# A change to a kernel

A Trainium2 kernel in raw Bass. Each change is traced through the code before it is run; then its result is given, and at the end why.

## The inputs

From the reference program:

~~~python
kernel_name = 'mk_flamingo_gated_d1_seqx_r4_2e12b6'
~~~

The reference program's inputs, by name, type and shape:

~~~text
x: float32 [2, 512, 256]
ctx_1024: float32 [2, 1024, 256]
mask_BxSxS2_bk1: bool [2, 512, 1024]
g_xattn: float32 [1]
g_ffn: float32 [1]
L0_xattn_Wq: float32 [256, 1024]
L0_xattn_Wk: float32 [256, 1024]
L0_xattn_Wv: float32 [256, 1024]
L0_xattn_Wo: float32 [1024, 256]
L0_xattn_bo: float32 [256]
L0_ffn_Wg: float32 [256, 8]
L0_ffn_bg: float32 [8]
L0_ffn_W1: float32 [8, 256, 256]
L0_ffn_b1: float32 [8, 256]
L0_ffn_W2: float32 [8, 256, 256]
L0_ffn_b2: float32 [8, 256]
~~~

## The kernel

This version passes the check below. Parts that the changes do not touch are left out, as marked.

~~~python
from contextlib import ExitStack
import math
import concourse.bass as bass
from concourse import mybir
ALU = mybir.AluOpType
ACT = mybir.ActivationFunctionType
AX = mybir.AxisListType
F32 = mybir.dt.float32
BF16 = mybir.dt.bfloat16
I32 = mybir.dt.int32
U8 = mybir.dt.uint8
U16 = mybir.dt.uint16
P = 128
# ... lines 14 to 57 left out
        self.earlier = part("earlier", [P, qt, e])
# ... lines 59 to 64 left out
def flamingo_kernel(nc, x, ctx_in, mask, g_xattn, g_ffn, wq, wk, wv, wo, bo, wg, bg, w1, b1, w2, b2, out):
    B, N, D = x.shape
    S = ctx_in.shape[1]
    INNER = wq.shape[1]
    DH = 64
    H = INNER // DH
    E, _, I = w1.shape
# ... lines 72 to 74 left out
    DC = D // P
    IC = I // P
    QT = N // P
    TT = B * QT
    T = B * N
# ... lines 80 to 85 left out
    WK = WB * KB
    M = INNER // P
    PER = 2 * M
    KU = M // 2
# ... lines 90 to 99 left out
    with ExitStack() as stack:
        def sb(name, shape, dt=F32):
            return stack.enter_context(nc.sbuf_tensor(name, shape, dt))
        def sem(name):
            return stack.enter_context(nc.semaphore(name))
        wq_sb = sb("wq_sb", [P, DC, INNER])
        wk_sb = sb("wk_sb", [P, DC, INNER])
        wv_sb = sb("wv_sb", [P, DC, INNER])
        wo_sb = sb("wo_sb", [P, M, D])
        b1T = sb("b1T", [P, IC, E])
        b2_sb = sb("b2_sb", [P, E, D])
        wg_sb = sb("wg_sb", [P, DC, E])
# ... lines 112 to 118 left out
        ident = sb("ident", [P, P])
        ones = sb("ones", [P, P])
        before = sb("before", [P, P])
# ... lines 122 to 131 left out
        xnT = sb("xnT", [P, DC, T])
        q_sb = sb("q_sb", [P, B, M, N])
        w1_sb = q_sb[:, 0].rearrange("p m n -> p (m n)").rearrange("p (e c i) -> p e c i", e=E, c=DC)
# ... lines 135 to 155 left out
        ctxT = sb("ctxT", [P, DC, CK])
        k_sb = sb("k_sb", [P, M, CK])
# ... lines 158 to 161 left out
        xn = pT[:].rearrange("p a h k n -> p (a h k n)").rearrange("p (t d) -> p t d", d=D)
# ... lines 163 to 174 left out
        oT = sb("oT", [P, B + 1, M, N])
        o_flat = oT[:].rearrange("p s m n -> p (s m n)")
        w2_sb = o_flat[:, B * M * N:].rearrange("p (e c d) -> p e c d", e=E, c=IC)
        xn2 = wq_sb[:].rearrange("p c n -> p (c n)").rearrange("p (t d) -> p t d", d=D)
# ... lines 179 to 193 left out
        srow = [o_flat[:, b * E * RW:(b + 1) * E * RW].rearrange("p (t r) -> p t r", r=RW) for b in range(B + 1)]
        sxn = [wk_sb[:].rearrange("p c n -> p (c n)").rearrange("p (t d) -> p t d", d=D),
               xnT[:].rearrange("p c n -> p (c n)").rearrange("p (t d) -> p t d", d=D)]
        sxn.append(sxn[0])
        ffn = k_sb[:].rearrange("p m k -> p (m k)").rearrange("p (b s n) -> p b s n", b=4, s=2)
        sxT, h_sb, hT = (ffn[:, i] for i in range(3))
        s_bank = [stack.enter_context(nc.psum_tensor(f"s_bank{i}", [P, 2, 512], F32)) for i in range(2)]
        t_bank = stack.enter_context(nc.psum_tensor("t_bank", [P, 2, 512], F32))
        o_bank = stack.enter_context(nc.psum_tensor("o_bank", [P, 2, 512], F32))
        bank = [pair[:, i] for pair in (s_bank[0], s_bank[1], t_bank, o_bank) for i in range(2)]
        s_x = [None] + [sem(f"s_x{b}") for b in range(1, B)]
        s_x_tile = [sem(f"s_x_tile{q}") for q in range(QT)]
        s_wq = [sem(f"s_wq{half}") for half in range(2)]
        s_mask = [sem(f"s_mask{b}") for b in range(B)]
        s_wk = sem("s_wk")
        s_wv = sem("s_wv")
        s_small = sem("s_small")
        ident_ready = sem("ident_ready")
        pool_step = sem("pool_step")
        route_const = sem("route_const")
        var_ready = sem("var_ready")
        first_var = sem("first_var")
        first_std = sem("first_std")
        std_ready = sem("std_ready")
        ln_ready = sem("ln_ready")
# ... lines 219 to 225 stand in the diff
        gate_ready = sem("gate_ready")
        xb_ready = sem("xb_ready")
        s_first_ctx = [sem(f"s_first_ctx{b}") for b in range(B)]
        visits_listed = sem("visits_listed")
        first = Visit(sem, "first")
        later = Visit(sem, "later")
        visit_done = sem("visit_done")
        merge_arg = sem("merge_arg")
        merge_exp = sem("merge_exp")
        merge_step = sem("merge_step")
        merge_w = sem("merge_w")
        merge_ps = sem("merge_ps")
        merged = sem("merged")
        attn_done = sem("attn_done")
        s_wo = sem("s_wo")
        s_w1 = sem("s_w1")
        s_w2 = sem("s_w2")
        q_ps = sem("q_ps")
        q_even = sem("q_even")
        q_odd = sem("q_odd")
        wo_ready = sem("wo_ready")
        x2_ready = sem("x2_ready")
        xn2_ready = sem("xn2_ready")
        xt2_ps = sem("xt2_ps")
        xt2_sb = sem("xt2_sb")
        logit_ps = sem("logit_ps")
        count_ready = sem("count_ready")
        rank_ps = sem("rank_ps")
        place_ready = sem("place_ready")
        table_ready = sem("table_ready")
        s_empty = sem("s_empty")
        s_b1 = sem("s_b1")
        s_b2 = sem("s_b2")
        b1_ps = sem("b1_ps")
        b1_ready = sem("b1_ready")
        rank_taken = sem("rank_taken")
        s_sorted = sem("s_sorted")
        over_ready = sem("over_ready")
        over_listed = sem("over_listed")
        experts = [Experts(sem, name, loads) for name, loads in (("first", 1), ("second", E), ("over", 1))]
        b2_ready = sem("b2_ready")
        empty_ready = sem("empty_ready")
        s_out = sem("s_out")
        left_zero = sem("left_zero")
        head_rows = [slice(r * DH, (r + 1) * DH) for r in range(2)]
# ... lines 271 to 276 stand in the diff
            return k_sb[:, 2 * u - 2:2 * u, :].rearrange("p m k -> p (m k)"), bank[u % 4]
        def v_dst(v):
            half = INNER // 512
            return v_sb[:, v // half, (v % half) * 512:(v % half + 1) * 512], bank[4 + v]
        WIDE = P
        LEFT = WK - WIDE
        JOBS = M
        HALF = N // 2
        def unit_of(u):
            job, a = u // 2, u % 2
            return 2 * (job // 2) + a, job % 2
        pT_flat = pT[:].rearrange("p a h k n -> p (a h k n)")
        wide_pT = pT_flat[:, 0:4 * HALF].rearrange("p (a h n) -> p a h n", a=2, h=2)
        left_pT = pT_flat[:, 4 * HALF:5 * HALF]
        left_probs = pT_flat[:, 5 * HALF:7 * HALF].rearrange("p (s i r) -> p s i r", s=PB // 2, i=2)
        window_probs = probs[:].rearrange("p s i h k -> p s (i h k)")[:, :, 0:6 * WIDE]
        def window_part(u, i, h):
            at = 3 * WIDE * i + WK * h
            return window_probs[:, u % PB, at:at + WK]
        def window_wide(u):
            return window_probs[:, u % PB, :].rearrange("p (n k) -> p n k", n=4)[:, :, 0:WIDE]
        def window_left(u):
            return window_probs[:, u % PB, :].rearrange("p (i k) -> p i k", i=2)[:, :, WIDE:2 * WK - WIDE]\
                .rearrange("p i (h k) -> p i h k", h=2)
        wide_keys = (slice(0, WIDE), slice(LEFT, WK))
        left_keys = (slice(WIDE, WK), slice(0, LEFT))
# ... lines 303 to 307 left out
        left_rows = [slice(s * LEFT, (s + 1) * LEFT) for s in range(4)]
# ... lines 309 to 314 left out
        def _(sp):
# ... lines 316 to 321 left out
            def load_wq(half):
                cols = slice(half * INNER // 2, (half + 1) * INNER // 2)
                sp.dma_start(wq_sb[:, :, cols], wq.rearrange("(c p) n -> p c n", p=P)[:, :, cols]).then_inc(s_wq[half], 16)
# ... lines 325 to 423 left out
        def _(pool):
            nc.gpsimd.memset(ident[:], 0.0).then_inc(pool_step, 1)
# ... lines 426 to 430 left out
            nc.gpsimd.affine_select(out=ident[:], in_=ident[:], compare_op=ALU.not_equal, fill=1.0, base=0,
# ... lines 432 to 457 left out
            pool.wait_ge(ln_ready, TT)
# ... lines 459 to 557 left out
                            pool.nop()
                with pool.Else():
                    pool.nop()
                pool.wait_ge(s_out, 16 * B * E)
            chunk_expert = pool.alloc_register("pool_expert")
            pool.wait_ge(visit_ready, 1)
            with pool.If(pool.value_load(one_each[0:1, 1:2], min_val=0, max_val=1) > 0):
                rest(True)
            with pool.Else():
                rest(False)
        @block.scalar
        def _(act):
            act.dma_start(gate_in[:, 0:1], g_xattn.unsqueeze(0).broadcast_to([P, 1])).then_inc(s_small, 16)
            act.dma_start(gate_in[:, 1:2], g_ffn.unsqueeze(0).broadcast_to([P, 1])).then_inc(s_small, 16)
            act.wait_ge(ident_ready, E + 3)
            nc.scalar.activation(warm[:], eps[:], ACT.Sqrt)
            def std1(b):
                act.wait_ge(var_ready, b + 1)
                nc.scalar.activation(std[:, b * QT:(b + 1) * QT],
                                     rows[:, b * QT:(b + 1) * QT, VAR:VAR + 1].rearrange("p t o -> p (t o)"), ACT.Sqrt,
                                     bias=eps[:]).then_inc(std_ready, 1)
            def std2(tt):
                act.wait_ge(var_ready, B + tt + 1)
                nc.scalar.activation(std[:, tt:tt + 1], rows[:, tt, VAR:VAR + 1], ACT.Sqrt,
                                     bias=eps[:]).then_inc(std_ready, 1)
            def take_xt2(tt):
# ... lines 584 to 594 stand in the diff
            act.dma_start(wg_sb[:], wg.rearrange("(c p) e -> p c e", p=P)).then_inc(s_small, 16)
            done = act.alloc_register("act_done")
            act.reg_mov(done, 0)
            left = act.alloc_register("act_left")
            def take_q(b, m):
                act.wait_ge(q_ps, b * M + m + 1)
                nc.scalar.copy(q_sb[:, b, m, :], bank[m % 4]).then_inc(q_odd if m % 2 else q_even, 1)
            def take_exp(S, g, u, sums, tiles=(0, 1)):
                m, j = u // 2, u % 2
                for i in tiles:
                    act.wait_ge(S.negm_ready, 4 * g + (4 * u + 2 * i + 2))
                    for h in range(2):
                        at = (slice(None), 2 * j + i, slice(2 * m + h, 2 * m + h + 1))
                        last = nc.scalar.activation(probs[:, u % PB, i, h, :], probs[:, u % PB, i, h, :], ACT.Exp,
                                                    bias=sums[0][at], scale=-1.0, accum_out=sums[1][at])
                if i == 1:
                    last.then_inc(S.probs_ready, 1)
            def take_pT(S, g, u):
                act.wait_ge(S.ptrans_ready, g * 2 + (2 * u + 1))
                if u >= 2:
                    act.wait_ge(S.o_ready, g + (u - 1))
                nc.scalar.copy(pT[:, u % 2, 0].rearrange("p t n -> p (t n)"), bank[4]).then_inc(S.pT_act, 1)
            def take_o(S, g, u, slot):
                act.wait_ge(S.o_ready, g + (u + 1))
                nc.scalar.copy(*o_dst(slot, u)).then_inc(S.o_act, 1)
            def take_ctxT(S, n):
                act.wait_ge(S.ctxT_ps, n + (2 if S is later else 1))
                nc.scalar.copy(ctxT[:].rearrange("p c k -> p (c k)"), bank[0]).then_inc(S.ctxT_ready, 1)
            def take_window_ctxT(b):
                act.wait_ge(first.ctxT_ps, b + 1)
                nc.scalar.copy(ctxT[:, :, 0:WK], bank[0].rearrange("p (c k) -> p c k", c=DC)[:, :, 0:WK])\
                    .then_inc(first.ctxT_ready, 1)
            def window_exp(b, u):
                m, j = unit_of(u)
                for i in range(2):
                    act.wait_ge(first.negm_ready, 4 * b * PER + (4 * u + 2 * i + 2))
                    for h in range(2):
                        at = (slice(None), 2 * j + i, slice(2 * m + h, 2 * m + h + 1))
                        last = nc.scalar.activation(window_part(u, i, h), window_part(u, i, h), ACT.Exp,
                                                    bias=negm_run[at], scale=-1.0, accum_out=l_run[at])
                last.then_inc(first.probs_ready, 1)
            def job_pT_wide(b, job):
# ... lines 637 to 639 left out
                nc.scalar.copy(wide_pT[:, 1].rearrange("p h n -> p (h n)"), bank[5]).then_inc(first.pT_act, 1)
            def attend_window(b, fill, also):
                for u in range(0, KU, 2):
                    act.wait_ge(first.k_ps, b * KU + (u + 1))
                    nc.scalar.copy(*window_k_dst(u + 1)).then_inc(first.k_act, 1)
                    also(f"k{u}")
                act.wait_ge(first.v_ps, b * 3 + 1)
                nc.scalar.copy(*window_v_dst(0)).then_inc(first.v_act, 1)
# ... lines 648 to 650 left out
                nc.scalar.copy(*left_v_dst(0))
                nc.scalar.copy(*left_v_dst(1)).then_inc(first.v_act, 1)
# ... lines 653 to 661 left out
            def attend(S, n, slot, sums, fill, also):
                g = n * PER
                for u in range(0, KU, 2):
                    act.wait_ge(S.k_ps, n * KU + (u + 1))
                    nc.scalar.copy(*k_dst(u + 1)).then_inc(S.k_act, 1)
                    also(f"k{u}")
                for u in range(AHEAD):
                    take_exp(S, g, u, sums)
                    act.wait_ge(S.v_ps, n * VU + (2 * u + 1))
                    nc.scalar.copy(*v_dst(V_ORDER[2 * u])).then_inc(S.v_act, 1)
# ... lines 672 to 701 left out
                        attend(later, n, B, (negm, lsum), no_fill, no_fill)
                        act.wait_ge(merge_arg, n + 1)
                        nc.scalar.activation(w_old[:], w_old[:], ACT.Exp)
                        nc.scalar.activation(w_new[:], w_new[:], ACT.Exp).then_inc(merge_exp, 1)
                        act.reg_add(done, done, 1)
                        act.reg_add(left, left, -1)
                    with act.Else():
                        act.nop()
            def take_sxT(X, p):
                act.wait_ge(X.sxT_ps, p + 1)
                if p >= 2:
                    act.wait_ge(X.hT_ps, p - 1)
                nc.scalar.copy(sxT[:, p % 2, :], bank[p % 2][:, 0:D]).then_inc(X.sxT_ready, 1)
            def gelu(X, p, bias):
                act.wait_ge(X.hT_ps, p + 1)
                if p >= 2:
                    act.wait_ge(X.y_ps, p - 1)
                for ic in range(IC):
                    at = slice(ic * P, (ic + 1) * P)
                    last = nc.scalar.activation(hT[:, p % 2, at], hT_bank(p)[:, at], ACT.Gelu, bias=bias(ic))
                last.then_inc(X.hT_ready, 1)
            def expert_bias(e):
                return lambda ic: b1T[:, ic, e:e + 1]
            def rest(later_too):
                act.wait_ge(left_zero, 1)
                if later_too:
# ... lines 728 to 736 stand in the diff
                        std2(0)
                        std2(1)
                        take_xt2(0)
                        std2(2)
                        take_xt2(1)
                        if later_too:
                            take_ctxT(first, b)
                        else:
                            take_window_ctxT(b)
                        take_xt2(2)
                        std2(QT - 1)
                    also = no_fill if b == 0 else first_batch_xt2
                    if later_too:
                        attend(first, b, b, (negm_run, l_run), (lambda k: take_q(1, 2 * k)) if b == 0 else no_fill, also)
                        later_visits(b)
                    else:
                        attend_window(b, (lambda k: take_q(1, 2 * k)) if b == 0 else first_chunks, also)
                if later_too:
                    first_chunks(0)
                act.wait_ge(b1_ready, 1)
                for e in range(2):
                    gelu(experts[0], e, expert_bias(e))
                nc.scalar.activation(warm[:], eps[:], ACT.Sqrt)
                std2(QT)
                std2(QT + 1)
# ... lines 762 to 780 left out
                with act.If(act.value_load(over_any[0:1, 0:1], min_val=0, max_val=1) > 0):
                    act.wait_ge(over_listed, 1)
                    used = act.value_load(over_used[0:1, 0:1], min_val=0, max_val=NV)
                    for k in range(NV):
                        with act.If(used > k):
# ... lines 786 to 789 left out
                            nc.scalar.copy(h_sb[:, 0, :], bank[4][:, 0:I]).then_inc(experts[2].h_ready, 1)
# ... lines 791 to 807 left out
        def _(dve):
# ... lines 809 to 814 left out
            def variance(tiles):
                for t in tiles:
                    last = nc.vector.bn_stats(stats[:, t, :], x_sb[:, t, :])
                then(last)
                for t in tiles:
                    last = nc.vector.bn_aggr(rows[:, t, MEAN:MEAN + 2], stats[:, t, :])
                last.then_inc(var_ready, 1)
            def norm(a, z, dst, ready):
# ... lines 823 to 825 left out
                for t in range(a, z):
                    nc.vector.tensor_scalar(dst[:, t, :], x_sb[:, t, :], rows[:, t, MEAN:MEAN + 1],
                                            rows[:, t, RSTD:RSTD + 1], ALU.subtract, ALU.mult).then_inc(ready, 1)
            def take_q(b, m):
                dve.wait_ge(q_ps, b * M + m + 1)
                nc.vector.tensor_copy(q_sb[:, b, m, :], bank[m % 4]).then_inc(q_odd, 1)
            def any_visible(b):
                tiles_b = slice(b * QT, (b + 1) * QT)
# ... lines 834 to 868 left out
                    last = nc.vector.tensor_tensor(visit_cmp[:, b, 0:NC, :],
                                                   visited[:, b].unsqueeze(1).broadcast_to([1, NC, NC]),
                                                   e_before[0:1, 1:NC + 1, 0:NC], ALU.mult)
                then(last)
                then(nc.vector.tensor_reduce(visit_cum[:], visit_cmp[:, :, 0:NC, :], AX.X, ALU.add))
                for b in range(B):
                    nc.vector.tensor_tensor(visit_cmp[:, b, :, 0:NC - 1],
                                            visit_cum[:, b, 0:NC - 1].unsqueeze(1).broadcast_to([1, NC + 1, NC - 1]),
                                            tile_no[:, 0:NC + 1].unsqueeze(2).broadcast_to([1, NC + 1, NC - 1]),
                                            ALU.is_le)
                then(nc.vector.tensor_copy(visit[:, :, 0:1], visit_cum[:, :, NC - 1:NC]))
                then(nc.vector.tensor_reduce(visit_no[:], visit_cmp[:, :, :, 0:NC - 1], AX.X, ALU.add))
                nc.vector.tensor_copy(visit[:, :, 1:NC + 2], visit_no[:]).then_inc(visits_listed, 1)
                dve.wait_ge(visits_listed, 1)
            def first_variance(t):
                dve.wait_ge(s_x_tile[t], 16)
                then(nc.vector.bn_stats(stats[:, t, :], x_sb[:, t, :]))
                nc.vector.bn_aggr(rows[:, t, MEAN:MEAN + 2], stats[:, t, :]).then_inc(first_var, 1)
            def first_norm(t):
                dve.wait_ge(first_std, t + 1)
                then(nc.vector.reciprocal(rows[:, t, RSTD:RSTD + 1], std[:, t:t + 1]))
                nc.vector.tensor_scalar(xn[:, t, :], x_sb[:, t, :], rows[:, t, MEAN:MEAN + 1], rows[:, t, RSTD:RSTD + 1],
                                        ALU.subtract, ALU.mult).then_inc(ln_ready, 1)
            first_variance(0)
            for t in range(1, QT):
                first_variance(t)
# ... lines 895 to 902 stand in the diff
            dve.wait_ge(b1_ps, 1)
            nc.vector.tensor_copy(b1T[:].rearrange("p c e -> p (c e)"), bank[7][:, 0:IC * E]).then_inc(b1_ready, 1)
            dve.wait_ge(s_x[1], 16)
            variance(range(QT, TT))
            norm(QT, TT, xn, ln_ready)
            for m in range(5, M, 2):
                take_q(0, m)
            done = dve.alloc_register("dve_done")
            dve.reg_mov(done, 0)
            left = dve.alloc_register("dve_left")
            def route_logits(b):
                R = routes[b]
                shape = [P, QT, E]
                logits = bank[5][:, 0:QT * E].rearrange("p (t e) -> p t e", e=E)
                dve.wait_ge(logit_ps, b + 1)
                then(nc.vector.tensor_reduce(R.lmax[:], logits, AX.X, ALU.max))
                then(nc.vector.tensor_tensor(R.ismax[:], logits, R.lmax[:].unsqueeze(2).broadcast_to(shape),
                                             ALU.is_equal))
                then(nc.vector.tensor_tensor(R.ismax[:], R.ismax[:], first_w[:].unsqueeze(1).broadcast_to(shape),
                                             ALU.mult))
                then(nc.vector.tensor_reduce(R.lmax[:], R.ismax[:], AX.X, ALU.max))
                then(nc.vector.tensor_tensor(R.onehot[:], R.ismax[:], R.lmax[:].unsqueeze(2).broadcast_to(shape),
                                             ALU.is_equal))
                nc.vector.tensor_reduce(R.count[:], R.onehot[:].rearrange("p t e -> p e t"), AX.X, ALU.add)\
                    .then_inc(count_ready, 1)
            def route_earlier(b):
# ... lines 929 to 997 left out
            def take_max(S, g, u, low, tiles=(0, 1)):
                m, j = u // 2, u % 2
                if tiles[0] == 0:
# ... lines 1001 to 1005 left out
                for i in tiles:
# ... lines 1007 to 1045 left out
            def job_pT_rest(b, job):
                for part, (dst, src) in enumerate(((wide_pT[:, 0].rearrange("p h n -> p (h n)"), bank[4]),
# ... lines 1048 to 1051 left out
                    nc.vector.tensor_copy(dst, src).then_inc(first.pT_dve, 1)
# ... lines 1053 to 1148 left out
            def first_batch_straight(where):
                route_first_batch(where)
                if where == M - 2:
                    first_rows(range(2))
                elif where == M - 1:
                    first_rows(range(3, 6))
            def later_visits(b):
                dve.reg_mov(left, dve.value_load(visit[0:1, b, 0:1], min_val=1, max_val=NC))
                dve.reg_add(left, left, -1)
                with dve.Fori(0, NC - 1) as i:
                    with dve.If(dve.snap(left) > 0):
# ... lines 1160 to 1185 left out
                        dve.wait_ge(first.o_act, (b + 1) * M)
                        dve.wait_ge(first.o_dve, (b + 1) * M)
                        dve.wait_ge(later.o_act, (k + 1) * M)
                        dve.wait_ge(later.o_dve, (k + 1) * M)
                        for m in range(M):
                            if m + 1 < M:
                                if m >= 1:
                                    dve.wait_ge(merge_ps, k * M + m)
                                widen(m + 1)
                            dve.wait_ge(merge_ps, k * M + (m + 1))
# ... lines 1196 to 1198 left out
                            dve.wait_ge(merged, k * M + (m + 1))
# ... lines 1200 to 1248 left out
                with dve.If(dve.value_load(over_any[0:1, 0:1], min_val=0, max_val=1) > 0):
                    over_table()
                    used = dve.value_load(over_used[0:1, 0:1], min_val=0, max_val=NV)
                    for k in range(NV):
                        with dve.If(used > k):
                            dve.wait_ge(experts[2].s_rows[0], 16 * (k + 1))
                            norm_chunk(2, k)
                            take_y(2, k)
                        with dve.Else():
                            dve.nop()
                with dve.Else():
                    dve.nop()
            one = dve.value_load(one_each[0:1, 0:1], min_val=0, max_val=1)
            so_far = steps[0], stds[0]
            with dve.If(one > 0):
                rest(False)
            steps[0], stds[0] = so_far
            with dve.Else():
                rest(True)
        @block.tensor
        def _(pe):
            pe.sem_inc(later.ctxT_ps, 1)
            def keep_busy(count):
                for _ in range(count):
                    nc.tensor.matmul(bank[0][:, 0:P], ones[:], ones[:], start=True, stop=True)
# ... lines 1274 to 1280 stand in the diff
                        last = nc.tensor.transpose(bank[4 + c][:, i * P:(i + 1) * P],
# ... lines 1282 to 1295 stand in the diff
            def project_tile(tt):
                b, q = tt // QT, tt % QT
                if q == 1:
                    pe.wait_ge(first.o_dve, (b + 1) * M)
                elif q >= 2:
                    pe.wait_ge(x2_ready, tt - 1)
                for m in range(M):
                    last = nc.tensor.matmul(bank[6 + tt % 2][:, 0:D], oT[:, b, m, q * P:(q + 1) * P], wo_sb[:, m, :],
                                            start=(m == 0), stop=(m == M - 1))
                last.then_inc(wo_ready, 1)
            def xn2_transposes(tt):
                pe.wait_ge(xn2_ready, tt + 1)
                if tt >= 1:
                    pe.wait_ge(xt2_sb, tt)
                for c in range(DC):
                    last = nc.tensor.transpose(xt2_bank(tt)[:, c * P:(c + 1) * P], xn2[:, tt, c * P:(c + 1) * P],
                                               ident[:])
                last.then_inc(xt2_ps, 1)
            def tile_logits(tt):
                pe.wait_ge(xt2_sb, tt + 1)
                at = slice((tt % QT) * E, (tt % QT + 1) * E)
                for c in range(DC):
                    nc.tensor.matmul(bank[5][:, at], xnT[:, c, tt * P:(tt + 1) * P], wg_sb[:, c, :], start=(c == 0), stop=False)
                last = nc.tensor.matmul(bank[5][:, at], ones[0:1, :], bg_sb[0:1, :], start=False, stop=True)
                if tt % QT == QT - 1:
                    last.then_inc(logit_ps, 1)
            def ranks(b):
                pe.wait_ge(route_const, 1)
                pe.wait_ge(count_ready, b + 1)
                nc.tensor.matmul(bank[5][:, 64:64 + E], before[:], routes[b].count[:], start=True, stop=True)
                nc.tensor.matmul(bank[5][:, 64 + E:64 + 2 * E], ones[:], routes[b].count[:], start=True, stop=True)\
                    .then_inc(rank_ps, 1)
            def project_q(b, m):
                if m >= 4:
                    pe.wait_ge(q_odd if m % 2 else q_even, b * KU + m // 2 - 1)
                elif b > 0:
                    pe.wait_ge(first.negm_ready, 4 * (b * PER - 1 + m // 2))
                if b == 0 and m == M // 2:
                    pe.wait_ge(s_wq[1], 16)
# ... lines 1335 to 1342 stand in the diff
            def context(S, n, b):
                if S is first:
                    pe.wait_ge(s_first_ctx[b], 16)
                else:
                    pe.wait_ge(S.s_ctx, n * 16 + 16)
                pe.wait_ge(q_even, (b + 1) * KU - 1)
                for c in range(DC):
                    for t in range(KT):
                        last = nc.tensor.transpose(bank[0][:, c * CK + t * P:c * CK + (t + 1) * P],
                                                   ctx_sb[:, b, t, c * P:(c + 1) * P], ident[:])
                last.then_inc(S.ctxT_ps, 1)
            def window_context(b):
                pe.wait_ge(s_first_ctx[b], 32)
                pe.wait_ge(q_even, (b + 1) * KU - 1)
                for c in range(DC):
                    nc.tensor.transpose(bank[0][:, c * CK:c * CK + WIDE], ctx_sb[:, b, 0, c * P:(c + 1) * P], ident[:])
                    last = nc.tensor.transpose(bank[0][:, c * CK + WIDE:c * CK + WK], ctx_sb[0:LEFT, b, 1, c * P:(c + 1) * P],
                                               ident[0:LEFT, 0:LEFT])
                last.then_inc(first.ctxT_ps, 1)
            def attend_window(b, fill, also):
                g = b * PER
                def scores(u):
                    m, j = unit_of(u)
                    if u >= 2:
                        pe.wait_ge(first.negm_ready, 4 * g + 4 * (u - 1))
                    for i in range(2):
# ... lines 1369 to 1374 left out
                def transposes(job):
                    if job >= 1:
                        pe.wait_ge(first.pT_dve, b * PER + 2 * job)
                    for a in range(2):
# ... lines 1379 to 1382 left out
                        for i in range(2):
                            for h in range(2):
                                last = nc.tensor.transpose(bank[4 + a][:, h * HALF + i * P:h * HALF + (i + 1) * P],
                                                           window_wide(u)[:, 2 * i + h, :], ident[:])
# ... lines 1387 to 1390 left out
                    for i in range(2):
                        last = nc.tensor.transpose(bank[7][:, HALF + i * P:HALF + (i + 1) * P], left_probs[:, job % 2, i, :],
                                                   ident[:])
                    last.then_inc(first.ptrans_ready, 1)
                def values(job):
# ... lines 1396 to 1402 left out
                    for a in range(2):
                        if a == 1:
                            pe.wait_ge(first.pT_act, b * JOBS + (job + 1))
                        for h in range(2):
                            at = h * M + 2 * quad + a
                            last = nc.tensor.matmul(o_bank[head_rows[h], a, 0:HALF], v_sb[:, 0, at * DH:(at + 1) * DH],
                                                    wide_pT[:, a, h, :], start=False, stop=True)
                    last.then_inc(first.o_ready, 1)
                def project_v(v):
                    for c in range(DC):
                        if v < 2:
                            by_head = wv_sb[:, c, :].rearrange("p (m h d) -> p h m d", h=2, d=DH)
                            last = nc.tensor.matmul(window_v_dst(v)[1], ctxT[:, c, wide_keys[v]], by_head[:, v],
                                                    start=(c == 0), stop=(c == DC - 1))
                        else:
                            by_slot = wv_sb[:, c, :].rearrange("p (g s d) -> p s g d", s=4, d=DH)
                            for s in range(4):
                                last = nc.tensor.matmul(bank[7][left_rows[s], 0:256], ctxT[:, c, left_keys[s % 2]], by_slot[:, s],
                                                        start=(c == 0), stop=(c == DC - 1))
                    last.then_inc(first.v_ps, 1)
                pe.wait_ge(s_wk, 16)
                pe.wait_ge(q_even, (b + 1) * KU)
                pe.wait_ge(q_odd, (b + 1) * KU)
                pe.wait_ge(first.ctxT_ready, b + 1)
                for u in range(1, 1 + KU):
                    for i in range(2):
                        m = 2 * u - 2 + i
                        for c in range(DC):
                            last = nc.tensor.matmul(bank[u % 4][:, i * CK:i * CK + WK],
                                                    wk_sb[:, c, m * P:(m + 1) * P], ctxT[:, c, 0:WK],
                                                    start=(c == 0), stop=(c == DC - 1))
# ... lines 1434 to 1440 stand in the diff
                project_v(0)
                pe.wait_ge(first.k_act, b * 2 + 2)
                pe.wait_ge(first.k_dve, b * 2 + 2)
                scores(0)
                scores(1)
                also("v0")
                project_v(1)
                project_v(2)
                also("v1")
                for job in range(JOBS):
                    if job + 1 < JOBS:
                        scores(2 * job + 2)
                        scores(2 * job + 3)
                    elif b == 0:
                        fill(0)
                    if job == 0:
                        pe.wait_ge(first.v_act, b * 2 + 2)
                        pe.wait_ge(first.v_dve, b * 2 + 2)
                    else:
                        values(job - 1)
                    if job + 1 == JOBS and b > 0:
                        fill(0)
                    transposes(job)
                fill(1)
                values(JOBS - 1)
                fill(2)
                fill(3)
            def attend(S, n, b, fill, also):
# ... lines 1469 to 1480 left out
                def transposes(u):
# ... lines 1482 to 1485 left out
                    for h in range(2):
                        for t in range(KT):
                            for i in range(2):
                                last = nc.tensor.transpose(bank[4 + h][:, t * CK + i * P:t * CK + (i + 1) * P],
                                                           probs[:, u % PB, i, h, t * P:(t + 1) * P], ident[:])
                        last.then_inc(S.ptrans_ready, 1)
                def values(u):
# ... lines 1493 to 1495 left out
                    if u >= 2:
                        pe.wait_ge(S.o_dve if u % 2 else S.o_act, n * M + u // 2)
                    for t in range(KT):
                        for h in range(2):
                            last = nc.tensor.matmul(bank[6 + u % 2][h * DH:(h + 1) * DH, 0:CK],
                                                    v_sb[:, t, (2 * m + h) * DH:(2 * m + h + 1) * DH],
                                                    pT[:, u % 2, h, t, :], start=(t == 0), stop=(t == KT - 1))
                    last.then_inc(S.o_ready, 1)
                def project_v(v):
                    t, half = v // (INNER // 512), v % (INNER // 512)
                    for c in range(DC):
                        last = nc.tensor.matmul(bank[4 + v], ctxT[:, c, t * P:(t + 1) * P],
                                                wv_sb[:, c, half * 512:(half + 1) * 512],
                                                start=(c == 0), stop=(c == DC - 1))
                    last.then_inc(S.v_ps, 1)
                pe.wait_ge(s_wk, 16)
                pe.wait_ge(q_even, (b + 1) * KU)
                pe.wait_ge(q_odd, (b + 1) * KU)
                pe.wait_ge(S.ctxT_ready, n + 1)
                for u in range(1, 1 + KU):
                    for i in range(2):
                        m = 2 * u - 2 + i
                        for c in range(DC):
                            last = nc.tensor.matmul(bank[u % 4][:, i * CK:(i + 1) * CK],
                                                    wk_sb[:, c, m * P:(m + 1) * P], ctxT[:, c, :],
                                                    start=(c == 0), stop=(c == DC - 1))
# ... lines 1522 to 1528 stand in the diff
                project_v(V_ORDER[0])
                pe.wait_ge(S.k_act, n * 2 + 2)
                pe.wait_ge(S.k_dve, n * 2 + 2)
                scores(0)
                also("v0")
                project_v(V_ORDER[1])
                scores(1)
                project_v(V_ORDER[2])
                also("v1")
                project_v(V_ORDER[3])
                for u in range(PER):
                    if u + AHEAD < PER:
                        scores(u + AHEAD)
                    else:
                        fill(u + AHEAD - PER)
                    if u == 0:
                        pe.wait_ge(S.v_act, n * 2 + 2)
                        pe.wait_ge(S.v_dve, n * 2 + 2)
                    if u >= 1:
                        values(u - 1)
                    transposes(u)
                fill(2)
                values(PER - 1)
                fill(3)
            def next_q(k):
                for m in (2 * k, 2 * k + 1):
                    project_q(1, m)
            def no_fill(k):
                pass
            def first_batch_logits(where):
                if where == "k1":
                    tile_logits(2)
                elif where == "k2":
                    xn2_transposes(3)
                elif where == "k3":
                    tile_logits(3)
                elif where == "v0":
                    ranks(0)
                elif where == "v1":
                    pe.wait_ge(rank_taken, 2)
            def before_projection(b, later_too):
                pe.wait_ge(s_wo, 16)
                if later_too:
                    pe.wait_ge(attn_done, b + 1)
                    pe.wait_ge(first.o_act, (b + 1) * M)
                else:
# ... lines 1575 to 1581 stand in the diff
                    for ic in range(IC):
                        last = nc.tensor.transpose(bank[7][:, ic * E:(ic + 1) * E], b1_rows[:, ic * P:(ic + 1) * P],
                                                   ident[0:E, 0:E])
                    last.then_inc(b1_ps, 1)
            def chunk_transposes(g, p):
                X = experts[g]
                pe.wait_ge(X.sxn_ready, p + 1)
                if p >= 2:
                    pe.wait_ge(X.sxT_ready, p - 1)
                for c in range(DC):
                    last = nc.tensor.transpose(bank[p % 2][:, c * P:(c + 1) * P], sxn[g][:, p, c * P:(c + 1) * P], ident[:])
                last.then_inc(X.sxT_ps, 1)
            def hidden(g, e):
                X = experts[g]
                pe.wait_ge(X.sxT_ready, e + 1)
                if e >= 2:
                    pe.wait_ge(X.hT_ready, e - 1)
                for ic in range(IC):
                    for c in range(DC):
                        last = nc.tensor.matmul(hT_bank(e)[:, ic * P:(ic + 1) * P], w1_sb[:, e, c, ic * P:(ic + 1) * P],
                                                sxT[:, e % 2, c * P:(c + 1) * P], start=(c == 0), stop=(c == DC - 1))
                last.then_inc(X.hT_ps, 1)
            def result(g, p, weights):
                X = experts[g]
                pe.wait_ge(X.hT_ready, p + 1)
                if p >= 2:
# ... lines 1608 to 1622 left out
            def later_visits(b):
                pe.reg_mov(left, pe.value_load(visit[0:1, b, 0:1], min_val=1, max_val=NC))
                pe.reg_add(left, left, -1)
                with pe.Fori(0, NC - 1):
                    with pe.If(pe.snap(left) > 0):
                        n = pe.snap(done)
                        pe.wait_ge(visit_done, n + 1)
                        pe.wait_ge(first.o_act, (b + 1) * M)
                        pe.wait_ge(first.o_dve, (b + 1) * M)
# ... lines 1632 to 1636 left out
                        for m in range(M):
                            pe.wait_ge(merge_w, n * M + (m + 1))
                            if m >= 2:
                                pe.wait_ge(merged, n * M + (m - 1))
                            for a in range(2):
                                for q in range(QT):
                                    last = nc.tensor.transpose(s_bank[m % 2][:, a, q * P:(q + 1) * P],
                                                               w_wide[:, m % 2, a, q]
                                                               .rearrange("p h d -> p (h d)"), ident[:])
                            last.then_inc(merge_ps, 1)
                        pe.wait_ge(merged, n * M + M)
# ... lines 1648 to 1651 left out
            def rest(later_too):
                xn_transposes(1)
# ... lines 1654 to 1724 left out
                with pe.If(pe.value_load(over_any[0:1, 0:1], min_val=0, max_val=1) > 0):
# ... lines 1726 to 1728 left out
                    for k in range(NV):
                        with pe.If(used > k):
# ... lines 1731 to 1735 left out
                            for c in range(DC):
                                last = nc.tensor.matmul(bank[4][:, 0:I], sxT[:, k % 2, c * P:(c + 1) * P],
                                                        w1_sb[:, bass.ds(e, 1), c, :].rearrange("p e i -> p (e i)"),
                                                        start=(c == 0), stop=(c == DC - 1))
                            last.then_inc(X.h_ps, 1)
                            pe.wait_ge(X.h_ready, k + 1)
                            for ic in range(IC):
                                last = nc.tensor.transpose(hT_bank(k)[:, ic * P:(ic + 1) * P], h_sb[:, 0, ic * P:(ic + 1) * P],
                                                           ident[:])
# ... lines 1745 to 1775 left out
~~~

## The check

Each version is built for the chip and then run in the instruction-level simulator with its race detector on. The run must end, and the outputs must be finite and agree with the reference within bounds. A version can fail by a data race, a semaphore race, a deadlock, NaN or inf, wrong values, a read of memory that it has not written, or a refusal by the build. The simulator fills memory that was never written with NaN and refuses most reads of bytes that still belong to an earlier tile.

## Change 1, to the kernel above

~~~diff
--- before.py
+++ after.py
@@ -219,7 +219,8 @@
         dve_step = sem("dve_step")
         pro_ps = sem("pro_ps")
         pro_act = sem("pro_act")
-        pro_dve = sem("pro_dve")
+        first_xt_ps = sem("first_xt_ps")
+        first_xt_sb = sem("first_xt_sb")
         visit_part = sem("visit_part")
         visit_ps = sem("visit_ps")
         visit_ready = sem("visit_ready")
@@ -271,6 +272,7 @@
         def hT_bank(p):
             return bank[2 + p % 2]
         V_ORDER = (0, 2, 3, 1)
+        FIRST_CUTS = (0, 1, 2, QT)
         def xt2_bank(tt):
             return bank[4][:, (tt % 2) * D:(tt % 2 + 1) * D]
         def k_dst(u):
@@ -584,11 +586,20 @@
                 act.wait_ge(xt2_ps, tt + 1)
                 nc.scalar.copy(xnT[:, :, tt * P:(tt + 1) * P],
                                xt2_bank(tt).rearrange("p (c n) -> p c n", c=DC)).then_inc(xt2_sb, 1)
-            for t in range(QT):
+            def first_root(t):
                 act.wait_ge(first_var, t + 1)
                 nc.scalar.activation(std[:, t:t + 1], rows[:, t, VAR:VAR + 1], ACT.Sqrt, bias=eps[:]).then_inc(first_std, 1)
-            act.wait_ge(pro_ps, 1)
-            nc.scalar.copy(xnT[:, 0, 0:N], bank[4]).then_inc(pro_act, 1)
+            def first_xT(k):
+                a, z = FIRST_CUTS[k], FIRST_CUTS[k + 1]
+                act.wait_ge(first_xt_ps, z)
+                src = t_bank[:, :, 0:(z - a) * P] if k == 2 else bank[6 + k][:, 0:DC * P].rearrange("p (c n) -> p c n", c=DC)
+                nc.scalar.copy(xnT[:, :, a * P:z * P], src).then_inc(first_xt_sb, 1)
+            for t in range(3):
+                first_root(t)
+            first_xT(0)
+            first_root(3)
+            first_xT(1)
+            first_xT(2)
             act.dma_start(b1_rows, b1).then_inc(s_b1, 16)
             act.dma_start(bo_sb[:], bo.unsqueeze(0).broadcast_to([P, D])).then_inc(s_small, 16)
             act.dma_start(bg_sb[:], bg.unsqueeze(0).broadcast_to([P, E])).then_inc(s_small, 16)
@@ -728,9 +739,9 @@
                     take_ctxT(first, 0)
                 else:
                     take_window_ctxT(0)
-                act.wait_ge(pro_ps, 3)
+                act.wait_ge(pro_ps, 1)
                 nc.scalar.copy(xnT[:, 0, N:T], bank[4]).then_inc(pro_act, 1)
-                act.wait_ge(pro_ps, 4)
+                act.wait_ge(pro_ps, 2)
                 nc.scalar.copy(xnT[:, 1, N:T], bank[5]).then_inc(pro_act, 1)
                 for b in range(B):
                     if b > 0:
@@ -895,8 +906,6 @@
                 first_norm(t - 1)
             first_norm(QT - 1)
             dve.sem_inc(var_ready, 1)
-            dve.wait_ge(pro_ps, 2)
-            nc.vector.tensor_copy(xnT[:, 1, 0:N], bank[5]).then_inc(pro_dve, 1)
             any_visible(0)
             any_visible(1)
             find_windows()
@@ -1274,7 +1283,23 @@
             pe.wait_ge(ident_ready, 2)
             keep_busy(9)
             pe.wait_ge(ident_ready, E + 3)
-            def xn_transposes(b, between=(0,) * QT):
+            def first_transposes(tiles):
+                for i in tiles:
+                    pe.wait_ge(ln_ready, i + 1)
+                    for c in range(DC):
+                        dst = bank[6 + i][:, c * P:(c + 1) * P] if i < 2 else bank[4 + c][:, (i - 2) * P:(i - 1) * P]
+                        last = nc.tensor.transpose(dst, xn[:, i, c * P:(c + 1) * P], ident[:])
+                    last.then_inc(first_xt_ps, 1)
+            def first_queries(k):
+                at = slice(FIRST_CUTS[k] * P, FIRST_CUTS[k + 1] * P)
+                pe.wait_ge(first_xt_sb, k + 1)
+                for m in range(M // 2):
+                    for c in range(DC):
+                        last = nc.tensor.matmul(bank[m][:, at], wq_sb[:, c, m * P:(m + 1) * P], xnT[:, c, at],
+                                                start=(c == 0), stop=(c == DC - 1))
+                    if FIRST_CUTS[k + 1] == QT:
+                        last.then_inc(q_ps, 1)
+            def xn_transposes(b):
                 for i in range(QT):
                     pe.wait_ge(ln_ready, b * QT + i + 1)
                     for c in range(DC):
@@ -1282,14 +1307,16 @@
                                                    xn[:, b * QT + i, c * P:(c + 1) * P], ident[:])
                         if i == QT - 1:
                             last.then_inc(pro_ps, 1)
-                    keep_busy(between[i])
             def visit_sums():
                 pe.wait_ge(visit_part, B)
                 nc.tensor.matmul(bank[6][0:1, 0:B * NB], ones[:, 0:1], visit_p[:].rearrange("p b c -> p (b c)"),
                                  start=True, stop=True).then_inc(visit_ps, 1)
-            xn_transposes(0, (2, 1, 0, 1))
+            first_transposes((0, 1))
             pe.wait_ge(s_wq[0], 16)
-            pe.wait_ge(pro_act, 1)
+            first_queries(0)
+            first_transposes((2, 3))
+            first_queries(1)
+            first_queries(2)
             done = pe.alloc_register("pe_done")
             pe.reg_mov(done, 0)
             left = pe.alloc_register("pe_left")
@@ -1335,8 +1362,6 @@
                 for c in range(DC):
                     if b == 0 and m == 4 and c == 1:
                         visit_sums()
-                    if b == 0 and m == 0 and c == 1:
-                        pe.wait_ge(pro_dve, 1)
                     last = nc.tensor.matmul(bank[m % 4], wq_sb[:, c, m * P:(m + 1) * P],
                                             xnT[:, c, b * N:(b + 1) * N], start=(c == 0), stop=(c == DC - 1))
                 last.then_inc(q_ps, 1)
@@ -1434,7 +1459,7 @@
                     last.then_inc(first.k_ps, 1)
                     also(f"k{u}")
                 pe.wait_ge(s_wv, 16)
-                pe.wait_ge(pro_act, 3)
+                pe.wait_ge(pro_act, 2)
                 pe.wait_ge(b1_ready, 1)
                 if b > 0:
                     pe.wait_ge(x2_ready, b * QT)
@@ -1522,7 +1547,7 @@
                     last.then_inc(S.k_ps, 1)
                     also(f"k{u}")
                 pe.wait_ge(s_wv, 16)
-                pe.wait_ge(pro_act, 3)
+                pe.wait_ge(pro_act, 2)
                 pe.wait_ge(b1_ready, 1)
                 if b > 0:
                     pe.wait_ge(x2_ready, b * QT)
@@ -1575,7 +1600,7 @@
                     pe.wait_ge(first.o_dve, (b + 1) * M)
                 pe.wait_ge(first.pT_act, (b + 1) * (PER if later_too else M))
                 pe.wait_ge(first.pT_dve, (b + 1) * PER)
-            for m in range(M):
+            for m in range(M // 2, M):
                 project_q(0, m)
                 if m == 4:
                     pe.wait_ge(s_b1, 16)
~~~

### Trace

1. Diff by hunk.
- Semaphores: `pro_dve` goes; `first_xt_ps` and `first_xt_sb` come.
- `FIRST_CUTS = (0, 1, 2, QT)`.
- Scalar prologue: roots interleaved with three copies `first_xT(k)` from `bank[6]`, `bank[7]` and `t_bank` into `xnT[:, :, a*P:z*P]`. The single `pro_act` copy of `bank[4]` goes.
- Scalar `rest`: `pro_ps` waits 3, 4 become 1, 2.
- Vector: the `pro_ps` wait and the `bank[5]` copy go.
- Tensor: `first_transposes` and `first_queries` replace `xn_transposes(0, ...)`; `between` goes.
- `project_q`: the `pro_dve` wait goes.
- Two `pro_act` waits go from 3 to 2.
- Query loop starts at `M // 2`.

2. Shapes. `bank[m % 4]` takes N columns in 512-wide banks; the scalar `rest` handles tiles 0, 1, 2 and `QT - 1`, and the new scalar code names roots 0 to 3. So QT = 4, N = 512. The copy of `bank[4]` into chunk 0 and `bank[5]` into chunk 1 gives DC = 2. `project_q` waits on `s_wq[1]` at `m == M // 2`, and the old bank reuse guard begins at m = 4, so M = 8 fits. Cuts are 0, 1, 2, 4. The banks are s_bank 0-3, t_bank 4-5, o_bank 6-7.

3. Do the copy shapes and waits match the transposes? Tile 0 goes to bank 6 columns 0:128 and 128:256 and raises `first_xt_ps` to 1; tile 1 does so in bank 7 (2). Tile 2 goes to columns 0:128 of banks 4 and 5 (3), tile 3 to columns 128:256 (4). `first_xT(0)` waits for z = 1, reads `bank[6][:, 0:256]` as [P,2,128] and writes xnT columns 0:128. k = 1 waits for 2 and reads bank 7. k = 2 waits for 4, reads `t_bank[:, :, 0:256]`, [P,2,256], into columns 256:512. All shapes agree. A ScalarE read of PSUM over several banks is allowed: the Trainium skill, "Advanced Engine Details and Errata", says one instruction may read multiple PSUM banks.

4. Could a tensor write meet a scalar read in one bank? While bank 6 is read, the tensor queue writes bank 7, then waits at `pe.wait_ge(first_xt_sb, k + 1)` with k = 0. While bank 7 is read, it may write banks 0-3 or 4-5. While banks 4-5 are read (after all four tiles), it runs `first_queries(1)` on banks 0-3 and then waits for 3. Next use of bank 6 is `visit_sums` at m = 4, and of bank 7 the b1 transposes; both follow `first_xt_sb >= 3`. Next use of banks 4-5 is `xn_transposes(1)` in `rest`, also after 3. No overlap is left.

5. Does splitting one query bank into three column groups lose sums? For bank m, k = 0: c = 0 with start, c = 1 adds on columns 0:128. k = 1 does the pair on 128:256, k = 2 on 256:512. A start clears bits over the whole 2 KiB bank and leaves data, as the skill's PSUM page states. Each pair is closed before the next start in that bank, so no open group has its bits cleared. `keep_busy` wrote bank 0 earlier on the same queue; the m = 0 start overwrites those columns.

6. `q_ps` counts. Only k = 2 increments, once for each m = 0..3, giving 1..4, and `project_q(0, 4..7)` gives 5..8: the same total as before. `take_q` waits for `m + 1`. The PSUM page says matmuls start and complete in program order, so the k = 0 and k = 1 columns have landed when the k = 2 increment fires. Scalar may read bank 0 while the tensor queue fills bank 1: a different bank. Bank 0 is rewritten only at m = 4 after `q_even >= 1`; the guards for m = 5, 6, 7 are untouched.

7. Operand readiness. `first_queries` reads wq columns m*P for m < 4, the first half of INNER, after `pe.wait_ge(s_wq[0], 16)`. m = 4 waits on `s_wq[1]` in `project_q`. Reads of `xnT[:, c, at]` follow `first_xt_sb` k + 1, while scalar writes other columns only. `project_q(0, m >= 4)` reads all 512 columns after 3. So both the removed `pro_dve` wait and the removed `pro_act` wait are covered.

8. Is there a cycle? Scalar: roots 0, 1, 2, copy 0, root 3, copy 1, copy 2. Vector: variance 0; variance 1, norm 0; variance 2, norm 1; variance 3, norm 2; norm 3. Norms 0-2 need only `first_std` 1-3, given before copy 0. Copy 0 needs tile 0 transposed, which needs `ln_ready >= 1`. Root 3 needs variance 3, which sits behind norm 1. Tensor tiles 0 and 1 are issued before the `s_wq[0]` wait, so copies 0 and 1 do not depend on the weights. Tile 2 needs norm 2 and tile 3 needs norm 3, which needs root 3, which of the copies needs only copy 0. Copy 2 then needs tile 3. Every chain ends. What the loading queue does before `load_wq(0)` is left out.

9. Old counters. `xn_transposes(1)` alone now raises `pro_ps`, to 1 for c = 0 and 2 for c = 1; the waits say 1 and 2. `pro_act` reaches 2 from the two copies in `rest`; both printed tensor waits say 2 and guard banks 4-5 before `project_v`. `first_xt_ps` has one incrementing engine, as has `first_xt_sb`, so no wait can be met by a foreign increment. Whether any left-out line waits on `pro_ps` or `pro_act` is not visible; none is assumed.

10. Neighbours of removed code. On vector, the removed `pro_ps` wait and xnT copy leave `sem_inc(var_ready, 1)` followed by `any_visible(0)`. Printed consumers there have their own waits, such as `b1_ps` and `s_x[1]`. Does anything later rely on the vector write of xnT? Later writes of xnT are by scalar (`take_xt2`), on the queue that now wrote all of it. The `b1_rows` load starts after copy 2, which is after all four tiles' transposes, so later than before. Its backing bytes are in left-out lines.

11. `between` is gone from the signature. `rest` calls `xn_transposes(1)`, which used zeros, so nothing else shifts. The lost `keep_busy` only wrote bank 0 as filler.

12. Forecast: no fault follows from the printed lines. The riskiest new access is scalar reading `t_bank` across banks 4 and 5 beside tensor work. It closes through `act.wait_ge(first_xt_ps, z)` with z = 4 before it, and `pe.wait_ge(first_xt_sb, k + 1)` with k = 2 before later writes to those banks. The remaining doubt is a stale count in left-out lines. A pass is expected.

Verdict before the run: it passes the check (chance of passing: 88 in 100).

### Result

The version passed the check.

## Why change 1 passed

A near version failed with a data race:

~~~text
PsumBankConflict: PSUM bank conflict (core 0): PE WRITE(t_bank) and the earlier Activation READ(t_bank) both use PSUM bank 4, partitions 0-31, and nothing orders them: the earlier instruction is Activation instruction #7 and engine PE is only synchronized with Activation instructions through #5.
Prior Instruction I-1958 : ACT TensorCopy wait:S[first_xt_ps]>=1 out=[dt.float32@xnT_set:[[2048, 128], [1024, 2], [1, 128]]] in=[dt.float32@t_bank_set:[[1024, 128], [512, 2], [1, 128]]]  update:S[first_xt_sb]++1
[cut]
~~~

From that version to this one:

~~~diff
--- before.py
+++ after.py
@@ -593,5 +593,6 @@
                 a, z = FIRST_CUTS[k], FIRST_CUTS[k + 1]
                 act.wait_ge(first_xt_ps, z)
-                nc.scalar.copy(xnT[:, :, a * P:z * P], t_bank[:, :, a * P:z * P]).then_inc(first_xt_sb, 1)
+                src = t_bank[:, :, 0:(z - a) * P] if k == 2 else bank[6 + k][:, 0:DC * P].rearrange("p (c n) -> p c n", c=DC)
+                nc.scalar.copy(xnT[:, :, a * P:z * P], src).then_inc(first_xt_sb, 1)
             for t in range(3):
                 first_root(t)
@@ -1287,5 +1288,6 @@
                     pe.wait_ge(ln_ready, i + 1)
                     for c in range(DC):
-                        last = nc.tensor.transpose(bank[4 + c][:, i * P:(i + 1) * P], xn[:, i, c * P:(c + 1) * P], ident[:])
+                        dst = bank[6 + i][:, c * P:(c + 1) * P] if i < 2 else bank[4 + c][:, (i - 2) * P:(i - 1) * P]
+                        last = nc.tensor.transpose(dst, xn[:, i, c * P:(c + 1) * P], ident[:])
                     last.then_inc(first_xt_ps, 1)
             def first_queries(k):
~~~

The easiest place to break was the overlap of Scalar's first copy with Tensor's next transposes. `first_transposes((0, 1))` issues tiles 0 and 1 with only `ln_ready` waits, so tile 1 can be written while `first_xT(0)` reads tile 0.

The deciding line is `dst = bank[6 + i][:, c * P:(c + 1) * P] if i < 2 else bank[4 + c][:, (i - 2) * P:(i - 1) * P]`, with the matching `src`. Tile 0 uses bank 6 and tile 1 bank 7. Tiles 2 and 3 share banks 4 and 5, but one copy takes both after `first_xt_ps` reaches 4.

The near version put every tile in `bank[4 + c]` at columns `i * P`. Its message names an Activation read of `t_bank` waiting for `first_xt_ps` >= 1, which is the k = 0 copy, against a PE write to bank 4. That write is likely tile 1's c = 0 transpose; the message does not name its tile.

The rule comes from the message and the Trainium skill's PSUM page alike: two engines may not touch one bank and 32-partition quadrant unordered, even at disjoint columns. The query banks hold too: each c = 0, 1 pair closes before the next start in its bank.

The trace in hindsight. The forecast was right. Step 4 decided it: "While bank 6 is read, the tensor queue writes bank 7" is exactly the overlap on which the near version failed. Step 12 named the copy from `t_bank` as riskiest; its closing waits are valid, but the near run points to copy 0 against the following tile.

No step that carried the forecast proved false; one sentence of step 10 claims too much. Recounted: `q_ps` runs 1 to 4, then 5 to 8; `pro_ps` ends at 2 and `pro_act` at 2; `first_xt_ps` reaches 4.

Step 10 says that later writes of `xnT` are by scalar (`take_xt2`). That does not hold on the printed lines: `sxn[1]` is also a view of `xnT`, `chunk_transposes` reads it after `sxn_ready`, and the lines that fill it are not printed. Step 9 left open a stale wait in unseen lines, and step 8 the loading queue; the pass settles both for the simulator on the paths that ran. A run on a chip: not run.

To carry over. When a whole-tensor PSUM copy is split into per-tile copies so that two engines overlap, check that each tile still being read sits in a different bank or 32-partition quadrant from the tile being written, not merely in different columns, unless a semaphore orders them.
